# A change to a kernel

A Trainium2 kernel in raw Bass. Each change is traced through the code before it is run; then its result is given, and at the end why.

## The kernel

This version passes the check below. Parts that the changes do not touch are left out, as marked.

~~~python
from contextlib import ExitStack
import numpy as np
import concourse.bass as bass
from concourse import mybir
F32 = mybir.dt.float32
F32R = mybir.dt.float32r
I32 = mybir.dt.int32
U32 = mybir.dt.uint32
ALU = mybir.AluOpType
ACT = mybir.ActivationFunctionType
AX = mybir.AxisListType.X
B, T, D, S = 8, 100, 512, 722
DC = D // 128
E = 8
CAP = 256
PASSES = (2 * B * T + E * (CAP - 1)) // CAP
# ... lines 17 to 26 left out
EPS = 1e-5
NEG = -1.0e30
class Steps:
    def __init__(self, eng, sem, first=0):
        self.eng, self.sem, self.first, self.n = eng, sem, first, 0
    def note(self, ins):
        self.n += 1
        return ins.then_inc(self.sem, 1)
    def settle(self):
        self.eng.wait_ge(self.sem, self.first + self.n)
    def link(self, ins):
        self.note(ins)
        self.settle()
class Core:
    def __init__(self, nc, ctx, a):
        self.nc, self.ctx, self.a, self.sems = nc, ctx, a, []
        self.ps = ctx.enter_context(nc.psum_tensor("banks", [128, 8, 512], F32))
# ... lines 44 to 46 left out
        self.st = self.sb(ctx, "stats", [T, B, 6])
# ... lines 48 to 50 left out
        self.table = self.sb(ctx, "table", [1, 16], I32)
        self.rows = nc.dram_tensor("slot_rows", ((PASSES + 1) * CAP, D), F32, kind="Internal").ap()
        self.outs = nc.dram_tensor("slot_outs", (PASSES * CAP, D), F32, kind="Internal").ap()
    def sb(self, ctx, name, shape, dt=F32):
        return ctx.enter_context(self.nc.sbuf_tensor(name, shape, dt))
    def sem(self, name):
        self.sems.append(self.nc.alloc_semaphore(name=name))
        return self.sems[-1]
# ... lines 59 to 64 left out
def aggregate(k, own, st, mv, rs, var_ready, some=range(B)):
# ... lines 66 to 69 left out
    part = slice(some[0], some[-1] + 1)
    nc.vector.tensor_scalar(rs[:, part], mv[:, part, 1], EPS, None, ALU.add).then_inc(var_ready, 1)
def root(k, pool, rs, var_ready, rstd_ready, turn):
    pool.wait_ge(var_ready, turn)
    pool.tensor_tensor(rs, rs, k.nhalf[:, 0:rs.shape[1]], ALU.pow).then_inc(rstd_ready, 1)
def double_norm(k, dve, own, mv, rs, rs2, var_ready, rstd_ready):
# ... lines 76 to 78 left out
    nc.vector.tensor_scalar(rs2[:], rs2[:], EPS, None, ALU.add).then_inc(var_ready, 1)
# ... lines 80 to 83 left out
def attention_0(k):
    nc, a, ps = k.nc, k.a, k.ps
    with ExitStack() as c:
# ... lines 87 to 92 left out
        ctxT = [k.sb(c, f"a0_ctx{u}", [128, DC, T]) for u in range(2)]
# ... lines 94 to 98 left out
        P = [k.sb(c, f"a0_P{u}", [T, H0, T]) for u in range(2)]
        PT = [k.sb(c, f"a0_PT{u}", [T, H0, T]) for u in range(2)]
        yT = [k.sb(c, f"a0_yT{u}", [128, DC, T]) for u in range(2)]
        st = k.sb(c, "a0_st", [T, B, 6])
        mv = k.sb(c, "a0_mv", [T, B, 2])
        rs = k.sb(c, "a0_rs", [T, B])
        own_s, va, ri = k.sem("a0_stats_own"), k.sem("a0_variance"), k.sem("a0_rstd")
# ... lines 106 to 114 left out
        ctx_in = [k.sem(f"a0_ctx_in{u}") for u in range(2)]
# ... lines 116 to 121 left out
        own_v, own_a = k.sem("a0_dve_own"), k.sem("a0_act_own")
# ... lines 123 to 134 left out
        with nc.Block() as block:
            @block.sync
            def _(sp):
# ... lines 138 to 141 left out
                def load(b, u):
                    sp.wait_ge(m["v"], done_before(b))
                    src = a["ctxT"][bass.ds(b, 1)].rearrange("b (c p) s -> p (b c) s", p=128)
                    sp.dma_start(ctxT[u][:], src[:, :, 0:T]).then_inc(ctx_in[u], 16)
# ... lines 146 to 159 left out
            def _(pool):
# ... lines 161 to 178 left out
                pool.wait_ge(zeroed, 16 * (2 * PASSES + 1))
            @block.tensor
            def _(pe):
                for n in "t q kk v s y o".split():
                    pe.sem_inc(m[n], AHEAD)
                pe.wait_ge(made, 5)
                def turn(b, u, first=False):
                    pe.wait_ge(m["xn"], done(b))
                    if not first:
                        pe.wait_ge(pts, 4 * b - 3)
                    for cc in range(DC):
                        mm = nc.tensor.transpose(ps[:, 6, T * cc:T * cc + T],
                                                 xn[u][:, 128 * cc:128 * cc + 128], k.ident[0:T, 0:T])
                    mm.then_inc(m["t"], 1)
                def projections(b, u, first=False):
# ... lines 194 to 204 left out
                    pe.wait_ge(ctx_in[u], 8 * (b - u) + 16)
# ... lines 206 to 281 left out
            def _(dve):
                for n in "xn xT qs ks vs nm p os".split():
                    dve.sem_inc(m[n], AHEAD)
# ... lines 285 to 292 left out
                def normalise_rows(b, u):
                    dve.wait_ge(m["t"], done_before(b))
                    nc.vector.tensor_scalar(xn[u][:], at(k.x, b), at(mv, b)[:, 0:1], rs[:, bass.ds(b, 1)],
                                            ALU.subtract, ALU.mult).then_inc(m["xn"], 1)
# ... lines 297 to 300 left out
                def queries(b, u):
                    dve.wait_ge(m["q"], done(b))
                    nc.vector.tensor_tensor(qT[u][:], ps[:, 7, 0:DC * T].rearrange("p (c t) -> p c t", c=DC),
                                            bc(qb[:], T), ALU.add).then_inc(m["qs"], 1)
                def keys(b, u):
                    dve.wait_ge(m["kk"], done(b))
                    for r in range(4):
                        q = slice(32 * r, 32 * r + 32)
                        ins = nc.vector.tensor_tensor(kD[u][q, :, r, :],
                                                      ps[q, 4, 0:DC * T].rearrange("p (c t) -> p c t", c=DC),
                                                      bc(kb[q, :], T), ALU.add)
                    ins.then_inc(m["ks"], 1)
                def values(b, u):
                    dve.wait_ge(m["v"], done(b))
                    nc.vector.tensor_tensor(v[u][:], ps[0:T, 5, :], vb[:], ALU.add).then_inc(m["vs"], 1)
# ... lines 316 to 325 left out
                def normalise(b, u, own):
                    dve.wait_ge(m["e"], done(b))
                    own.link(nc.vector.reciprocal(rinv[:], sums[u][:]))
                    nc.vector.tensor_tensor(P[u][:], P[u][:], bc(rinv[:], T), ALU.mult).then_inc(m["p"], 1)
                def add_output(b, own):
# ... lines 331 to 333 left out
                    nc.vector.tensor_tensor(xb, xb, ob[:], ALU.add).then_inc(m["os"], 1)
                    dve.wait_ge(m["os"], done(b))
                    nc.vector.bn_stats(at(k.st, b), xb)
                def head():
                    own = Steps(dve, own_v)
                    dve.wait_ge(ri, 1)
# ... lines 340 to 347 left out
                    dve.wait_ge(ri, 2)
# ... lines 349 to 370 left out
            def _(act):
                act.sem_inc(m["e"], AHEAD)
                act.sem_inc(m["ys"], AHEAD)
                act.sem_inc(pts, 2)
                def exponents(b, u):
                    act.wait_ge(m["nm"], done(b))
                    act.wait_ge(m["p"], done_before(b))
                    for h in range(H0):
                        ins = nc.scalar.activation(P[u][:, h, :], P[u][:, h, :], ACT.Exp, bias=nmax[u][:, h:h + 1],
                                                   scale=HD0 ** -0.5, accum_out=sums[u][:, h:h + 1])
                    ins.then_inc(m["e"], 1)
# ... lines 382 to 395 left out
def route(k, layer, rows):
    nc, a, ps = k.nc, k.a, k.ps
    L = f"r{layer}_"
    with ExitStack() as c:
# ... lines 400 to 404 left out
        mv = k.sb(c, L + "mv", [T, B, 2])
        rs = k.sb(c, L + "rs", [T, B])
# ... lines 407 to 415 left out
        before = k.sb(c, L + "before", [T, B + 1, E])
# ... lines 417 to 419 left out
        passno = k.sb(c, L + "passno", [1, PASSES + 1, E])
        tf = k.sb(c, L + "tf", [1, 16])
        w_in = k.sem(L + "w_in")
        made = k.sem(L + "const")
        norm = k.sem(L + "rows_ready")
        t_done, x_done = k.sem(L + "transposed"), [k.sem(f"{L}xT_ready{u}") for u in range(2)]
# ... lines 426 to 432 stand in the diff
            def _(sp):
                sp.dma_start(wg[:], a[f"Wg{layer}"].rearrange("(c p) e -> p c e", p=128)).then_inc(w_in, 16)
                if layer == 0:
# ... lines 436 to 439 left out
            def _(pool):
# ... lines 441 to 443 left out
                pool.iota(passno[:], pattern=[[1, PASSES + 1], [0, E]], base=0, channel_multiplier=0,
                          allow_small_or_imprecise_dtypes=True).then_inc(made, 1)
                pool.wait_ge(made, 3)
                pool.affine_select(out=upper[:], in_=ones[:], compare_op=ALU.is_gt, fill=0.0,
                                   base=0, pattern=[[1, T]], channel_multiplier=-1).then_inc(made, 1)
# ... lines 449 to 454 stand in the diff
                    pe.wait_ge(norm, b + 1)
                    if b >= 4:
                        pe.wait_ge(x_done[b % 2], b // 2 - 1)
# ... lines 458 to 467 left out
                mm.then_inc(lg, 1)
# ... lines 469 to 474 left out
            def _(dve):
                own = Steps(dve, own_v)
                aggregate(k, own, k.st, mv, rs, va)
                dve.wait_ge(ri, 1)
                if layer == 0:
                    double_norm(k, dve, own, mv, rs, rs2, va, ri)
# ... lines 481 to 483 left out
                for b in range(B):
                    nc.vector.tensor_scalar(rows[:, b, :], k.x[:, b, :], mv[:, b, 0:1], scale[:, b:b + 1],
                                            ALU.subtract, ALU.mult).then_inc(norm, 1)
                if layer == 0:
                    dve.wait_ge(w_in, 64)
                for b in range(1, B, 2):
                    dve.wait_ge(t_done, b + 1)
                    if layer == 0:
                        for cc in range(DC):
                            ins = nc.vector.tensor_scalar(xT[:, b, cc, :], ps[:, b % 4, T * cc:T * cc + T],
                                                          gam[:, cc:cc + 1], bet[:, cc:cc + 1], ALU.mult, ALU.add)
                    else:
                        ins = nc.vector.tensor_copy(xT[:, b].rearrange("p c t -> p (c t)"), ps[:, b % 4, 0:DC * T])
                    ins.then_inc(x_done[1], 1)
# ... lines 498 to 504 left out
                dve.wait_ge(lg, 1)
                dve.wait_ge(made, 4)
                logits = ps[0:T, 4, 0:B * E].rearrange("p (b e) -> p b e", e=E)
                if layer == 0:
                    own.link(nc.vector.tensor_tensor(pr[:], logits, bg[:].unsqueeze(1).broadcast_to([T, B, E]), ALU.add))
                    own.link(nc.vector.tensor_reduce(sm[:], pr[:], AX, ALU.max))
                    nc.vector.tensor_tensor(pr[:], pr[:], bc(sm[:], E), ALU.subtract).then_inc(ex, 1)
# ... lines 512 to 517 left out
                for j in range(2):
# ... lines 519 to 522 left out
                    own.link(nc.vector.tensor_tensor(k.oh[j][:], bc(sm[:], E),
                                                     rev[:].unsqueeze(1).broadcast_to([T, B, E]), ALU.is_equal))
                    if j == 0:
                        own.link(nc.vector.scalar_tensor_tensor(out=pr[:], in0=k.oh[0][:], scalar=-3.0e38, in1=pr[:],
                                                                op0=ALU.mult, op1=ALU.add))
                nc.vector.tensor_tensor(sel[:], k.oh[0][:], k.oh[1][:], ALU.add).then_inc(sel_r, 1)
                if layer == 0:
                    own.link(nc.vector.tensor_tensor(sm[:], m1[:, 0, :], m1[:, 1, :], ALU.add))
                    own.link(nc.vector.tensor_scalar(sm[:], sm[:], 1e-8, None, ALU.add))
                    own.link(nc.vector.reciprocal(sm[:], sm[:]))
                    for j in range(2):
                        own.note(nc.vector.tensor_tensor(k.wt[:, j, :], m1[:, j, :], sm[:], ALU.mult))
                else:
                    nc.vector.tensor_tensor(sm[:], m1[:, 1, :], m1[:, 0, :], ALU.subtract).then_inc(ex, 1)
                    dve.wait_ge(exd, 1)
                    own.link(nc.vector.tensor_scalar(rs[:], sm[:], 1.0, None, ALU.add))
                    own.link(nc.vector.reciprocal(k.wt[:, 0, :], rs[:]))
                    own.note(nc.vector.tensor_tensor(k.wt[:, 1, :], k.wt[:, 0, :], sm[:], ALU.mult))
                own.note(nc.vector.memset(before[:, 0, :], 0.0))
                own.note(nc.vector.memset(start[:, 0:1], 0.0))
                own.link(nc.vector.memset(npass[:], 0.0))
                dve.wait_ge(cnt, 1)
                for b in range(B):
                    own.link(nc.vector.tensor_tensor(before[:, b + 1, :], before[:, b, :], ps[0:T, 6, E * b:E * b + E],
                                                     ALU.add))
                for n in range(-(-B * T // CAP)):
                    own.link(nc.vector.scalar_tensor_tensor(out=npass[:], in0=before[:, B, :], scalar=float(n * CAP),
# ... lines 550 to 555 stand in the diff
                own.link(nc.vector.tensor_tensor(pr[:], pr[:], ps[0:T, 5, 0:B * E].rearrange("p (b e) -> p b e", e=E),
                                                 ALU.add))
                for j in range(2):
# ... lines 559 to 572 stand in the diff
                    act.wait_ge(w_in, 64)
                for b in range(0, B, 2):
                    act.wait_ge(t_done, b + 1)
                    if layer == 0:
                        for cc in range(DC):
                            ins = nc.scalar.activation(xT[:, b, cc, :], ps[:, b % 4, T * cc:T * cc + T], ACT.Identity,
                                                       bias=bet[:, cc:cc + 1], scale=gam[:, cc:cc + 1])
                    else:
                        ins = nc.scalar.copy(xT[:, b].rearrange("p c t -> p (c t)"), ps[:, b % 4, 0:DC * T])
                    ins.then_inc(x_done[0], 1)
# ... lines 583 to 587 left out
def experts(k, layer, rows_in, s1=None):
    nc, a, ps = k.nc, k.a, k.ps
    L = f"e{layer}_"
    gated = layer == 1
    FG = 2 if gated else 4
    NB = 4 * FG
# ... lines 594 to 600 left out
    with ExitStack() as c:
# ... lines 602 to 605 left out
        xf = k.sb(c, L + "xf", [128, DC, CAP])
# ... lines 607 to 619 left out
        t_done, xf_v, xf_a = k.sem(L + "transposed"), k.sem(L + "xf_dve"), k.sem(L + "xf_act")
# ... lines 621 to 631 left out
        with nc.Block() as block:
            @block.sync
            def _(sp):
# ... lines 635 to 660 left out
                if s1 is not None:
                    for n in range(s1.AHEAD):
                        sp.dma_start(s1.ahead(n), s1.chunk(a, n)).then_inc(ahead, 16)
                    sp.dma_start(s1.gam[:], a["ln_g"]).then_inc(ahead, 16)
                    sp.dma_start(s1.bet[:], a["ln_b"]).then_inc(ahead, 16)
                    sp.wait_ge(ahead, 64)
            @block.gpsimd
            def _(pool):
# ... lines 669 to 674 left out
                pool.sem_inc(y_free, 1)
                with pool.Fori(0, n) as j:
# ... lines 677 to 681 left out
                    pool.sem_inc(y_free, 1)
            @block.tensor
            def _(pe):
                n = pe.value_load(last, min_val=LEAST, max_val=PASSES)
                pe.sem_inc(t_done, 1)
                pe.sem_inc(up_done, USED)
                pe.sem_inc(out_done, USED)
                def turn(j):
                    pe.wait_ge(x_in, j * 16 + 16)
                    pe.wait_ge(xf_v, j + 1)
                    pe.wait_ge(xf_a, j + 1)
                    for s in range(2):
                        for cc in range(DC):
                            mm = nc.tensor.transpose(ps[:, 6 + s, 128 * cc:128 * cc + 128],
                                                     xs[:, s, 128 * cc:128 * cc + 128], k.ident[:])
                    mm.then_inc(t_done, 1)
# ... lines 698 to 734 left out
            def _(dve):
                n = dve.value_load(last, min_val=LEAST, max_val=PASSES)
                dve.sem_inc(xf_v, 1)
                dve.sem_inc(xl_done, 1)
                dve.sem_inc(lo_done, Q)
                dve.sem_inc(h_done, 4)
                dve.sem_inc(y_v, 1)
                if gated:
                    dve.sem_inc(f_done, 4)
# ... lines 744 to 750 left out
                def rows(j):
                    dve.wait_ge(t_done, j + 2)
                    dve.wait_ge(xl_done, j + 1)
                    if gated:
                        ins = nc.vector.tensor_copy(xf[:, :, 0:128], ps[:, 6, :].rearrange("p (c t) -> p c t", c=DC))
                    else:
                        for cc in range(DC):
                            ins = nc.vector.tensor_scalar(xf[:, cc, 0:128], ps[:, 6, 128 * cc:128 * cc + 128],
                                                          gam[:, cc:cc + 1], bet[:, cc:cc + 1], ALU.mult, ALU.add)
                    ins.then_inc(xf_v, 1)
                def rows_low(j):
                    dve.wait_ge(xh_done, j + 1)
                    nc.vector.tensor_tensor(xl[:], xf[:], xh[:].bitcast(F32), ALU.subtract).then_inc(xl_done, 1)
# ... lines 764 to 767 left out
                with dve.Fori(0, n) as j:
                    for kb in range(NB):
                        dve.wait_ge(out_done, NB * j + USED + kb - 3)
                        if gated:
                            dve.wait_ge(a_done, NB * j + kb + 1 + 2)
                            nc.vector.tensor_tensor(hf[kb % 4][:], gt[kb % 2][:], ps[:, 2 + kb % 2, 0:CAP],
                                                    ALU.mult).then_inc(f_done, 1)
# ... lines 775 to 777 left out
                        nc.vector.tensor_tensor(hl[kb % 4][:], hf[kb % 4][:], hh[kb % 4][:].bitcast(F32),
                                                ALU.subtract).then_inc(h_done, 1)
# ... lines 780 to 788 left out
            def _(act):
                n = act.value_load(last, min_val=LEAST, max_val=PASSES)
                act.sem_inc(xf_a, 1)
                act.sem_inc(y_a, 1)
                if gated:
                    act.sem_inc(a_done, 2)
                else:
                    act.sem_inc(f_done, 4)
                    act.wait_ge(c_in, 48)
                def high(j, g, i):
                    q = g * CH + i
                    act.wait_ge(w_in[q], j * 16 + 16)
                    act.wait_ge(out_done if i == OUT else up_done, NB * j + 4 * g + 4)
                    nc.scalar.copy(hi[g % 2][i][:], raw[q % RAW][:]).then_inc(hi_done, 1)
                def rows(j):
                    act.wait_ge(t_done, j + 2)
                    act.wait_ge(xl_done, j + 1)
                    if gated:
                        ins = nc.scalar.copy(xf[:, :, 128:256], ps[:, 7, :].rearrange("p (c t) -> p c t", c=DC))
                    else:
                        for cc in range(DC):
                            ins = nc.scalar.activation(xf[:, cc, 128:256], ps[:, 7, 128 * cc:128 * cc + 128],
                                                       ACT.Identity, bias=bet[:, cc:cc + 1], scale=gam[:, cc:cc + 1])
                    ins.then_inc(xf_a, 1)
                def rows_high(j):
                    act.wait_ge(xf_v, j + 2)
                    act.wait_ge(xf_a, j + 2)
                    act.wait_ge(up_done, NB * j + USED)
                    nc.scalar.copy(xh[:], xf[:]).then_inc(xh_done, 1)
                for i in range(CH):
                    high(0, 0, i)
                rows(0)
                rows_high(0)
                with act.Fori(0, n) as j:
                    e = 0 if gated else act.value_load(k.table[0:1, bass.ds(j, 1)], min_val=0, max_val=E - 1)
                    for kb in range(NB):
# ... lines 825 to 832 left out
                        for dj, g, i in next_chunks(kb):
                            high(j + dj, g, i)
                        if kb == NB - 3:
                            rows(j + 1)
                    rows_high(j + 1)
                    act.wait_ge(out_done, NB * j + USED + NB)
                    act.wait_ge(y_free, j + 1)
                    nc.scalar.copy(y[:, 1, :], ps[:, 5, :]).then_inc(y_a, 1)
# ... lines 841 to 846 stand in the diff
        dT = k.sb(c, L + "dT", [T + E, B, T])
        w8 = k.sb(c, L + "w8", [T, 2, B, E])
        lg = k.sb(c, L + "lg", [T, D])
        lb = k.sb(c, L + "lb", [T, D])
        z = k.sb(c, L + "z", [T, B, D])
        mv = k.sb(c, L + "mv", [T, B, 2])
        rs = k.sb(c, L + "rs", [T, B])
# ... lines 854 to 856 left out
        dr, added = k.sem(L + "diagonals"), k.sem(L + "added")
        own_v = k.sem(L + "dve_own")
        fin, stored = k.sem(L + "out_ready"), k.sem(L + "stored")
        va, ri = k.sem(L + "variance"), k.sem(L + "rstd")
        with nc.Block() as block:
            @block.sync
            def _(sp):
                if layer == 0:
                    sp.dma_start(y[T:T + E, 1], a["b2"].unsqueeze(1).broadcast_to([E, B, D])).then_inc(c_in, 16)
                else:
                    sp.dma_start(lg[:], a["gam1"].partition_broadcast(T)).then_inc(c_in, 16)
# ... lines 868 to 873 left out
            def _(pool):
                for b in range(B):
                    for j in range(2):
                        pool.indirect_dma_start(out=y[0:T, j, b, :], out_offset=None, in_=k.outs[:, :],
# ... lines 878 to 884 stand in the diff
                    for b in range(B):
                        pe.wait_ge(dr, b + 1)
                        mm = nc.tensor.transpose(ps[0:T + E, b // 4, T * (b % 4):T * (b % 4) + T], dg[:, 1, b, :],
                                                 k.ident[0:T, 0:T])
# ... lines 889 to 891 left out
                for b in range(B):
# ... lines 893 to 896 left out
                    nc.tensor.matmul(ps[0:T, b, :], *second, start=False, stop=True).then_inc(added, 1)
            @block.vector
            def _(dve):
                own = Steps(dve, own_v)
                if layer == 0:
                    for j in range(2):
                        own.note(nc.vector.tensor_tensor(w8[:, j], k.oh[j][:], bc(k.wt[:, j, :], E), ALU.mult))
                    own.settle()
                    own.link(nc.vector.tensor_tensor(dg[:, 1, :, T:T + E], w8[:, 0], w8[:, 1], ALU.add))
                for b in range(B):
                    for j in range(2):
                        ins = nc.vector.tensor_scalar(dg[:, j, b, 0:T], k.ident[0:T, 0:T], k.wt[:, j, b:b + 1], None,
                                                      ALU.mult)
                    ins.then_inc(dr, 1)
                if layer == 0:
                    dve.wait_ge(wt, 1)
                    for g in range(2):
                        ins = nc.vector.tensor_copy(dT[:, 4 * g:4 * g + 4, :].rearrange("p b t -> p (b t)"),
                                                    ps[0:T + E, g, 0:4 * T])
                    ins.then_inc(wc, 1)
                if layer == 0:
                    for b in range(B):
                        dve.wait_ge(added, b + 1)
                        own.link(nc.vector.tensor_tensor(k.x[:, b, :], k.x[:, b, :], ps[0:T, b, :], ALU.add))
                        nc.vector.bn_stats(k.st[:, b, :], k.x[:, b, :])
                else:
# ... lines 923 to 939 stand in the diff
    AHEAD = 2
    def __init__(self, k, ctx):
        nc = k.nc
        self.q = nc.dram_tensor("own_q", (2, B, 128, IC, T), F32, kind="Internal").ap()
        self.kk = nc.dram_tensor("own_k", (2, B, 128, IC, T), F32, kind="Internal").ap()
        self.v = nc.dram_tensor("own_v", (B, T, INNER), F32, kind="Internal").ap()
        self.wo = k.sb(ctx, "a1_wo", [128, IC, D])
        self.gam = k.sb(ctx, "a1_gam", [128, DC])
# ... lines 948 to 953 stand in the diff
    def chunk(a, n):
        w, first = [(a["Wq"], 0), (a["Wkv"], 0), (a["Wkv"], INNER), (a["Wm"], 0)][n // 2]
        first += 512 * (n % 2)
        return w[:, first:first + 512].rearrange("(c p) n -> p c n", p=128)
def project(k, s1):
    nc, a, ps = k.nc, k.a, k.ps
    N = 4 * T
    with ExitStack() as c:
        CHUNKS = 8
        later = [k.sb(c, f"p_raw{n}", [128, DC, 512]) for n in range(4)]
        raw = [s1.ahead(n) if n < s1.AHEAD else later[n % 4][:] for n in range(CHUNKS)]
# ... lines 965 to 967 left out
        xf = k.sb(c, "p_xf", [128, DC, B * T])
# ... lines 969 to 973 left out
        scale = (HD1 ** -0.5, 1.0)
        mv = k.sb(c, "p_mv", [T, B, 2])
        rs = k.sb(c, "p_rs", [T, B])
# ... lines 977 to 990 stand in the diff
            def _(sp):
                sp.sem_inc(st_free, 2)
                for n in range(s1.AHEAD, CHUNKS):
# ... lines 994 to 999 stand in the diff
                root(k, pool, rs2[:], va, ri, 2)
                for t, n in ((s1.q, 0), (s1.kk, 1)):
                    for i in range(2):
                        for half in range(2):
# ... lines 1004 to 1010 stand in the diff
                            pool.sem_inc(st_free, 1)
                for n in range(2):
                    for b in range(B):
                        u = b % 2
                        pool.wait_ge(v_st[u], 4 * n + b // 2 + 1)
                        pool.dma_start(s1.v[b][:, 512 * n:512 * n + 512], vst[u][:]).then_inc(v_out[u], 16)
                for u in range(2):
                    pool.wait_ge(v_out[u], 16 * B)
# ... lines 1019 to 1033 stand in the diff
                        for half in range(2):
                            if t == 0 and i == 0:
# ... lines 1036 to 1043 stand in the diff
                                for n, (w, x, cc) in enumerate(terms):
                                    mm = nc.tensor.matmul(ps[:, m, 0:N], w[:, cc, 128 * m:128 * m + 128],
# ... lines 1046 to 1051 stand in the diff
                        if n == 0 and b < 4:
                            pe.wait_ge(st_lo, 4 + 32 - 3 + b)
                        else:
                            pe.wait_ge(v_st[b % 2], 4 * n + b // 2 - 1)
                        terms = [(x, w, cc) for cc in range(DC)
                                 for x, w in ((xh, hi[n]), (xh, lo[n]), (xl, hi[n]))]
                        for q, (x, w, cc) in enumerate(terms):
# ... lines 1059 to 1070 left out
            def _(dve):
                own = Steps(dve, own_v)
                dve.sem_inc(st_lo, 4)
                aggregate(k, own, k.st, mv, rs, va)
                dve.wait_ge(ri, 1)
                double_norm(k, dve, own, mv, rs, rs2, va, ri)
                def low_of(n, dst, top):
                    dve.wait_ge(hi_done, n + 1)
                    nc.vector.tensor_tensor(dst, raw[n],
                                            top.bitcast(F32), ALU.subtract).then_inc(lo_done, 1)
                def rows_low(b):
                    dve.wait_ge(xh_r, b + 1)
                    nc.vector.tensor_tensor(xl[:, :, T * b:T * b + T], xf[:, :, T * b:T * b + T],
                                            xh[:, :, T * b:T * b + T].bitcast(F32), ALU.subtract).then_inc(xl_r, 1)
# ... lines 1085 to 1091 stand in the diff
                    if b >= 2:
                        dve.wait_ge(t_done, b - 1)
                    nc.vector.tensor_scalar(xn[b % 2][:], k.x[:, b, :], mv[:, b, 0:1], rs2[:, b:b + 1],
                                            ALU.subtract, ALU.mult).then_inc(xn_r, 1)
                    if b >= 1:
                        rows_scaled(b - 1)
                    if b >= 2:
                        rows_low(b - 2)
                    if b == 4:
                        low_of(0, lo[0][:], hi[0][:])
                rows_scaled(B - 1)
                rows_low(B - 2)
                rows_low(B - 1)
                for t in range(2):
                    for i in range(2):
                        for half in range(2):
                            for m in range(4):
                                job = 8 * i + 4 * half + m
                                dve.wait_ge(st_hi, 16 * t + job + 1)
                                nc.vector.scalar_tensor_tensor(
                                    out=stl[half][:, :, m, :], in0=ps[:, m, 0:N].rearrange("p (b t) -> p b t", t=T),
                                    scalar=scale[t], in1=sth[half][:, :, m, :].bitcast(F32),
                                    op0=ALU.mult, op1=ALU.subtract).then_inc(st_lo, 1)
                            if half == 0:
                                if i == 0:
                                    low_of(2 * t + 1, lo[1][:], hi[1][:])
                                else:
# ... lines 1119 to 1134 stand in the diff
                    act.wait_ge(xf_v, b + 1)
                    nc.scalar.copy(xh[:, :, T * b:T * b + T], xf[:, :, T * b:T * b + T]).then_inc(xh_r, 1)
                    if b == 0:
                        nc.scalar.copy(hi[0][:], raw[0]).then_inc(hi_done, 1)
                def high(n, dst):
                    if n >= s1.AHEAD:
                        act.wait_ge(w_in[n], 16)
                    nc.scalar.copy(dst, raw[n]).then_inc(hi_done, 1)
                for t in range(2):
                    for i in range(2):
                        for half in range(2):
                            act.wait_ge(st_free, 4 * t + 2 * i + half + 1)
                            for m in range(4):
                                job = 8 * i + 4 * half + m
                                act.wait_ge(pj, 16 * t + job + 8 + 1)
                                nc.scalar.activation(sth[half][:, :, m, :], ps[:, m, 0:N].rearrange("p (b t) -> p b t", t=T),
                                                     ACT.Identity, scale=scale[t]).then_inc(st_hi, 1)
                            if half == 0:
                                if i == 0:
                                    act.wait_ge(pj, 16 * t + 8)
                                    high(2 * t + 1, hi[1][:])
                                else:
                                    act.wait_ge(pj, 16 * t + 16)
                                    high(2 * t + 2, hi[0][:])
# ... lines 1159 to 1168 stand in the diff
def attend(k, s1):
    nc, a, ps = k.nc, k.a, k.ps
    NB = len(MB)
    NV = 2 * NB
    ORDER = [(0, 0), (1, 0), (0, 1), (1, 1)] + [(nb, g) for nb in range(2, NB) for g in range(2)]
    FINAL = [max(n for n in range(NV) if ORDER[n][0] == nb) for nb in range(NB)]
    MIDDLE = {0: 0, 1: 2, 2: 3, 3: 5, 4: 7, 5: 9, 6: 11}
    END = {0: 1, 2: 4, 3: 6, 4: 8, 5: 10}
    SPLIT = {0: (1, 2), 1: (1, 3), 2: (1, 4), 3: (1, 5), 6: (2, 0), 7: (2, 1)}
    WIDE = [(0, 512), (512, KEYS - 512)]
# ... lines 1179 to 1185 stand in the diff
        kT = [k.sb(c, f"a1_kT{u}", [128, 2, KEYS], F32R) for u in range(SLOTS)]
        v = [k.sb(c, f"a1_v{u}", [128, len(KB1), INNER]) for u in range(2)]
        P = [k.sb(c, f"a1_P{u}", [T, KEYS]) for u in range(4)]
        PT = [k.sb(c, f"a1_PT{u}", [128, len(KB1), T]) for u in range(4)]
# ... lines 1190 to 1195 left out
        craw_in = [k.sem(f"a1_craw_in{u}") for u in range(3)]
# ... lines 1197 to 1202 left out
        ri, pn, pt = k.sem("a1_rinv"), k.sem("a1_prob"), k.sem("a1_prob_turned")
# ... lines 1204 to 1206 left out
        od, os_, own_v = k.sem("a1_o"), k.sem("a1_added"), k.sem("a1_dve_own")
# ... lines 1208 to 1224 left out
        with nc.Block() as block:
            @block.sync
            def _(sp):
                def context(b, nb):
                    b, nb = b + nb // NB, nb % NB
                    if type(b) is int and b >= B:
                        return
                    first, size = MB[nb][0] - T, MB[nb][1]
                    after(sp, cl_done, NB * b + nb - 2)
                    src = a["ctxT"][bass.ds(b, 1)].rearrange("b (c p) s -> p (b c) s", p=128)
                    sp.dma_start(craw[nb % 3][:, :, 0:size], src[:, :, first:first + size])\
                        .then_inc(craw_in[nb % 3], 16)
                def own(b, m):
# ... lines 1238 to 1242 left out
                    for two in range(2):
                        r = slice(64 * two, 64 * two + 64)
                        sp.dma_start(qD[s][r, :, two, :].bitcast(F32),
                                     s1.q[:, bass.ds(b, 1), r, m, :].rearrange("n b p t -> p (n b) t"))\
                            .then_inc(qk_in[s], 16)
                    sp.dma_start(kT[s][:, :, 0:T].bitcast(F32),
                                 s1.kk[:, bass.ds(b, 1), :, m, :].rearrange("n b p t -> p (n b) t"))\
                        .then_inc(qk_in[s], 16)
                def own_values(b, u):
# ... lines 1252 to 1259 stand in the diff
                own_values(0, 0)
                own_values(1, 1)
                sp.dma_start(s1.wo[:], a["Wo"].rearrange("(c p) n -> p c n", p=128)).then_inc(o_in, 16)
                sp.dma_start(bo[:], a["bo"].partition_broadcast(T)).then_inc(o_in, 16)
                for nb in range(3, NB + 4):
                    context(0, nb)
                def step(b, u, m, left):
                    if left >= 0:
                        own(b, m + SLOTS - 1)
                    if m in SPLIT and left >= SPLIT[m][0]:
                        context(b + SPLIT[m][0], SPLIT[m][1] + 2)
# ... lines 1271 to 1278 left out
            def _(pe):
                def values(b, n, bank):
                    nb, g = ORDER[n]
                    size = MB[nb][1]
                    pe.wait_ge(cl_done, NB * b + nb + 1)
                    terms = [(x, w, cc) for cc in range(DC) for x, w in
                             ((ch[nb % 3], s1.wm[0]), (ch[nb % 3], s1.wm[1]), (cl[nb % 3], s1.wm[0]))]
# ... lines 1286 to 1316 left out
                def turn(p, m, two):
                    h = 2 * p + two
                    pe.wait_ge(pn, h + 1)
                    after(pe, pt_v, h)
                    after(pe, pt_a, h)
                    for n, (first, size) in enumerate(KB1):
                        mm = nc.tensor.transpose(ps[0:size, 4 + n // 5, T * (n % 5):T * (n % 5) + T],
                                                 P[(2 * m + two) % 4][:, first:first + size], k.ident[0:T, 0:T])
                    mm.then_inc(pt, 1)
# ... lines 1326 to 1386 left out
            def copy_values(eng, copy, done, b, u, n, bank):
                nb, g = ORDER[n]
                size = MB[nb][1]
                eng.wait_ge(val, NV * b + n + 1)
                copy(v[u][0:size, 1 + nb, 512 * g:512 * g + 512], ps[0:size, bank, :]).then_inc(done, 1)
# ... lines 1392 to 1399 left out
            def _(dve):
                dve.sem_inc(os_, 1)
                def split(b, nb):
                    b, nb = b + nb // NB, nb % NB
                    size = MB[nb][1]
                    dve.wait_ge(ch_done, NB * b + nb + 1)
                    nc.vector.tensor_tensor(cl[nb % 3][:, :, 0:size], craw[nb % 3][:, :, 0:size],
                                            ch[nb % 3][:, :, 0:size].bitcast(F32), ALU.subtract).then_inc(cl_done, 1)
# ... lines 1408 to 1410 left out
                def keys(p, m):
                    s = m % SLOTS
                    dve.wait_ge(th, p + 1)
                    nc.vector.tensor_tensor(kT[s][:, 1, T:KEYS], two_banks(4)[:, 0:S],
                                            kT[s][:, 0, T:KEYS].bitcast(F32), ALU.subtract).then_inc(tl, 1)
# ... lines 1416 to 1420 left out
                def normalise(p, m, two):
                    h = 2 * m + two
                    dve.wait_ge(ex, 2 * p + two + 1)
                    nc.vector.reciprocal(rinv[:, h:h + 1], sums[:, h:h + 1]).then_inc(ri, 1)
                    dve.wait_ge(ri, 2 * p + two + 1)
# ... lines 1426 to 1431 left out
                def step(b, u, m, left):
# ... lines 1433 to 1453 left out
                    if m == 1 and exists(p - 2):
                        xb = at(k.x, b - 1)
                        dve.wait_ge(od, b)
                        nc.vector.tensor_tensor(xb, xb, ps[0:T, 6, :], ALU.add).then_inc(own_v, 1)
                        dve.wait_ge(own_v, b)
                        nc.vector.tensor_tensor(xb, xb, bo[:], ALU.add).then_inc(os_, 1)
# ... lines 1460 to 1465 left out
            def _(act):
                act.sem_inc(ys, 2)
                def split(b, nb):
                    b, nb = b + nb // NB, nb % NB
                    size = MB[nb][1]
                    act.wait_ge(craw_in[nb % 3], 32 * b + 16 * (nb // 3) + 16)
                    pb, pn_ = (b, nb - 3) if nb >= 3 else (b - 1, nb + 3)
                    after(act, val, NV * pb + FINAL[pn_] + 1)
                    nc.scalar.copy(ch[nb % 3][:, :, 0:size], craw[nb % 3][:, :, 0:size]).then_inc(ch_done, 1)
# ... lines 1475 to 1514 left out
def build(nc, a):
    with ExitStack() as ctx:
        k = Core(nc, ctx, a)
        def routed(layer, s1=None):
# ... lines 1519 to 1526 left out
        with ExitStack() as shared:
            s1 = Attention1(k, shared)
# ... lines 1529 to 1570 left out
~~~

## The check

Each version is built for the chip and then run in the instruction-level simulator with its race detector on. The run must end, and the outputs must be finite and agree with the reference within bounds. A version can fail by a data race, a semaphore race, a deadlock, NaN or inf, wrong values, a read of memory that it has not written, or a refusal by the build. The simulator fills memory that was never written with NaN and refuses most reads of bytes that still belong to an earlier tile.

## Change 1, to the kernel above

~~~diff
--- before.py
+++ after.py
@@ -426,7 +426,7 @@
         lg = k.sem(L + "logits")
         ex, exd = k.sem(L + "exp_asked"), k.sem(L + "exp_done")
         sel_r, cnt = k.sem(L + "chosen"), k.sem(L + "counted")
-        own_v = k.sem(L + "dve_own")
+        own_v, own_p, started = k.sem(L + "dve_own"), k.sem(L + "pool_own"), k.sem(L + "first_passes")
         va, ri = k.sem(L + "variance"), k.sem(L + "rstd")
         with nc.Block() as block:
             @block.sync
@@ -449,6 +449,16 @@
                 root(k, pool, rs[:], va, ri, 1)
                 if layer == 0:
                     root(k, pool, rs2[:], va, ri, 2)
+                own = Steps(pool, own_p)
+                own.note(pool.memset(tf[:], 0.0))
+                pool.wait_ge(started, 1)
+                for half in (4, 2, 1):
+                    own.link(pool.tensor_tensor(passno[:, :, 0:half], passno[:, :, 0:half],
+                                                passno[:, :, half:2 * half], ALU.add))
+                own.link(pool.tensor_copy(tf[:, 0:PASSES + 1], passno[:, :, 0]))
+                own.link(pool.tensor_scalar(tf[:], tf[:], float(E - 1), None, ALU.min))
+                own.link(pool.tensor_copy(tf[:, 15:16], start[0:1, E:E + 1]))
+                own.link(pool.tensor_copy(k.table[:], tf[:]))
             @block.tensor
             def _(pe):
                 for b in range(B):
@@ -550,6 +560,8 @@
                                                             in1=npass[:], op0=ALU.is_gt, op1=ALU.add))
                 for e in range(E):
                     own.link(nc.vector.tensor_tensor(start[:, e + 1:e + 2], start[:, e:e + 1], npass[:, e:e + 1], ALU.add))
+                nc.vector.tensor_tensor(passno[:], passno[:], start[0:1, 1:E + 1].unsqueeze(1)
+                                        .broadcast_to([1, PASSES + 1, E]), ALU.is_ge).then_inc(started, 1)
                 own.link(nc.vector.scalar_tensor_tensor(out=pr[:], in0=start[:, 0:E].unsqueeze(1).broadcast_to([T, B, E]),
                                                         scalar=float(CAP), in1=before[:, 0:B, :],
                                                         op0=ALU.mult, op1=ALU.add))
@@ -559,14 +571,6 @@
                     own.link(nc.vector.tensor_tensor(t1[:], pr[:], k.oh[j][:], ALU.mult))
                     own.link(nc.vector.tensor_reduce(slotf[:, j, :], t1[:], AX, ALU.add))
                 own.note(nc.vector.tensor_copy(k.slot[:], slotf[:]))
-                own.link(nc.vector.tensor_tensor(passno[:], passno[:],
-                                                 start[0:1, 1:E + 1].unsqueeze(1).broadcast_to([1, PASSES + 1, E]), ALU.is_ge))
-                own.note(nc.vector.memset(tf[:], 0.0))
-                own.settle()
-                own.link(nc.vector.tensor_reduce(tf[:, 0:PASSES + 1], passno[:], AX, ALU.add))
-                own.link(nc.vector.tensor_scalar(tf[:], tf[:], float(E - 1), None, ALU.min))
-                own.link(nc.vector.tensor_copy(tf[:, 15:16], start[0:1, E:E + 1]))
-                own.link(nc.vector.tensor_copy(k.table[:], tf[:]))
             @block.scalar
             def _(act):
                 if layer == 0:
@@ -841,6 +845,7 @@
 def combine(k, layer):
     nc, a, ps = k.nc, k.a, k.ps
     L = f"c{layer}_"
+    EARLY = B - 2
     with ExitStack() as c:
         y = k.sb(c, L + "y", [T + E, 2, B, D])
         dg = k.sb(c, L + "dg", [T, 2, B, T + E])
@@ -878,7 +883,8 @@
                                                 in_offset=bass.IndirectOffsetOnAxis(ap=k.slot[:, j, b:b + 1], axis=0))\
                             .then_inc(y_in[b], 16)
                 if layer == 1:
-                    root(k, pool, rs[:], va, ri, 1)
+                    root(k, pool, rs[:, 0:EARLY], va, ri, 1)
+                    root(k, pool, rs[:, EARLY:B], va, ri, 2)
             @block.tensor
             def _(pe):
                 if layer == 0:
@@ -923,17 +929,18 @@
                     dve.wait_ge(c_in, 32)
                     for b in range(B):
                         own.note(nc.vector.tensor_tensor(k.x[:, b, :], k.x[:, b, :], lb[:], ALU.add))
+                    for n, part in enumerate((slice(0, EARLY), slice(EARLY, B))):
+                        for b in range(B)[part]:
+                            dve.wait_ge(added, b + 1)
+                            own.link(nc.vector.bn_stats(k.st[:, b, :], ps[0:T, b, :]))
+                            own.link(nc.vector.bn_aggr(mv[:, b, :], k.st[:, b, :]))
+                            own.note(nc.vector.scalar_tensor_tensor(out=z[:, b, :], in0=ps[0:T, b, :],
+                                                                    scalar=mv[:, b, 0:1], in1=lg[:],
+                                                                    op0=ALU.subtract, op1=ALU.mult))
+                        own.settle()
+                        nc.vector.tensor_scalar(rs[:, part], mv[:, part, 1], EPS, None, ALU.add).then_inc(va, 1)
                     for b in range(B):
-                        dve.wait_ge(added, b + 1)
-                        own.link(nc.vector.bn_stats(k.st[:, b, :], ps[0:T, b, :]))
-                        own.link(nc.vector.bn_aggr(mv[:, b, :], k.st[:, b, :]))
-                        own.note(nc.vector.scalar_tensor_tensor(out=z[:, b, :], in0=ps[0:T, b, :],
-                                                                scalar=mv[:, b, 0:1], in1=lg[:],
-                                                                op0=ALU.subtract, op1=ALU.mult))
-                    own.settle()
-                    nc.vector.tensor_scalar(rs[:], mv[:, :, 1], EPS, None, ALU.add).then_inc(va, 1)
-                    dve.wait_ge(ri, 1)
-                    for b in range(B):
+                        dve.wait_ge(ri, 1 if b < EARLY else 2)
                         nc.vector.scalar_tensor_tensor(out=k.x[:, b, :], in0=z[:, b, :], scalar=rs[:, b:b + 1],
                                                        in1=k.x[:, b, :], op0=ALU.mult, op1=ALU.add).then_inc(fin, 1)
 class Attention1:
@@ -948,6 +955,7 @@
         self.bet = k.sb(ctx, "a1_bet", [128, DC])
     def context_weights(self, k, ctx):
         self.wm = [k.sb(ctx, f"a1_wm{n}", [128, DC, INNER], F32R) for n in range(2)]
+        self.craw = [k.sb(ctx, f"a1_craw{u}", [128, DC, 128]) for u in range(3)]
     def ahead(self, n):
         return self.wo[:, 4 * n:4 * n + 4, :]
     @staticmethod
@@ -977,14 +985,16 @@
         rs2 = k.sb(c, "p_rs2", [T, B])
         va, ri, own_v = k.sem("p_variance"), k.sem("p_rstd"), k.sem("p_dve_own")
         xn_r, t_done = k.sem("p_xn_ready"), k.sem("p_transposed")
-        xf_v = k.sem("p_xf_dve")
+        xf_v, ctx_in = k.sem("p_xf_dve"), k.sem("p_ctx_in")
         xf_r, xh_r, xl_r = k.sem("p_xf"), k.sem("p_xh"), k.sem("p_xl")
         w_in = [k.sem(f"p_w_in{n}") for n in range(8)]
         hi_done, lo_done = k.sem("p_hi_done"), k.sem("p_lo_done")
         pj, st_hi, st_lo = k.sem("p_projected"), k.sem("p_staged_hi"), k.sem("p_staged_lo")
         st_out, st_free = k.sem("p_stored"), k.sem("p_stage_free")
         v_st, v_out = [k.sem(f"p_v_staged{u}") for u in range(2)], [k.sem(f"p_v_stored{u}") for u in range(2)]
-        def out_of(t, pair, g, i, half):
+        def row_bank(b, cc):
+            return 4 + 2 * (b % 2) + cc // 2
+        def out_of(t, pair, i, half):
             return t[pair, 4 * half:4 * half + 4, :, 4 * i:4 * i + 4, :].rearrange("b p m t -> p b (m t)")
         with nc.Block() as block:
             @block.sync
@@ -994,6 +1004,10 @@
                     if n >= s1.AHEAD + 4:
                         sp.wait_ge(lo_done, n - 3)
                     sp.dma_start(raw[n], s1.chunk(a, n)).then_inc(w_in[n], 16)
+                for nb in range(3):
+                    sp.dma_start(s1.craw[nb][:], a["ctxT"][0].rearrange("(c p) s -> p c s", p=128)
+                                 [:, :, 128 * nb:128 * nb + 128]).then_inc(ctx_in, 16)
+                sp.wait_ge(ctx_in, 48)
             @block.gpsimd
             def _(pool):
                 root(k, pool, rs[:], va, ri, 1)
@@ -1004,7 +1018,7 @@
                             g = 4 * n + 2 * i + half
                             pool.wait_ge(st_lo, 4 * g + 4 + 4)
                             for pair, tile in ((0, sth), (1, stl)):
-                                pool.dma_start(out_of(t, pair, g, i, half),
+                                pool.dma_start(out_of(t, pair, i, half),
                                                tile[half][:].bitcast(F32).rearrange("p b m t -> p b (m t)"))\
                                     .then_inc(st_out, 16)
                             pool.wait_ge(st_out, 32 * (g + 1))
@@ -1019,15 +1033,17 @@
             @block.tensor
             def _(pe):
                 pe.sem_inc(pj, 8)
-                for b in range(B):
+                def turn(b):
                     pe.wait_ge(xn_r, b + 1)
-                    if b >= 4:
-                        pe.wait_ge(xf_r, b - 3)
-                        pe.wait_ge(xf_v, b - 3)
+                    if b >= 2:
+                        pe.wait_ge(xf_r, b - 1)
+                        pe.wait_ge(xf_v, b - 1)
                     for cc in range(DC):
-                        mm = nc.tensor.transpose(ps[:, 4 * (cc // 2) + b % 4, T * cc:T * cc + T],
+                        mm = nc.tensor.transpose(ps[:, row_bank(b, cc), T * cc:T * cc + T],
                                                  xn[b % 2][:, 128 * cc:128 * cc + 128], k.ident[0:T, 0:T])
                     mm.then_inc(t_done, 1)
+                for b in range(4):
+                    turn(b)
                 for t in range(2):
                     for i in range(2):
                         pe.wait_ge(lo_done, 2 * t + i + 1)
@@ -1036,8 +1052,6 @@
                                 pe.wait_ge(xl_r, 4 * half + 4)
                             for m in range(4):
                                 job = 8 * i + 4 * half + m
-                                if t == 0 and job < 4:
-                                    pe.wait_ge(xf_r, 4 + m + 1)
                                 pe.wait_ge(st_lo, 16 * t + job + 1)
                                 terms = [(w, x, cc) for cc in range(DC)
                                          for w, x in ((hi[i], xh), (hi[i], xl), (lo[i], xh))]
@@ -1046,6 +1060,8 @@
                                                           x[:, cc, N * half:N * half + N],
                                                           start=n == 0, stop=n == len(terms) - 1)
                                 mm.then_inc(pj, 1)
+                                if t == 0 and job < 4:
+                                    turn(4 + job)
                 for n in range(2):
                     pe.wait_ge(lo_done, 4 + n + 1)
                     for b in range(B):
@@ -1085,7 +1101,7 @@
                 def rows_scaled(b):
                     dve.wait_ge(t_done, b + 1)
                     for cc in range(DC // 2, DC):
-                        ins = nc.vector.tensor_scalar(xf[:, cc, T * b:T * b + T], ps[:, 4 + b % 4, T * cc:T * cc + T],
+                        ins = nc.vector.tensor_scalar(xf[:, cc, T * b:T * b + T], ps[:, row_bank(b, cc), T * cc:T * cc + T],
                                                       s1.gam[:, cc:cc + 1], s1.bet[:, cc:cc + 1], ALU.mult, ALU.add)
                     ins.then_inc(xf_v, 1)
                 for b in range(B):
@@ -1119,16 +1135,16 @@
                                     low_of(2 * t + 2, lo[0][:], hi[0][:])
                 run = staged_v(dve, nc.vector.tensor_copy, 1)
                 low_of(5, lo[1][:], hi[1][:])
+                low_of(6, s1.wm[1][:, :, 0:512], s1.wm[0][:, :, 0:512])
                 run(0)
-                low_of(6, s1.wm[1][:, :, 0:512], s1.wm[0][:, :, 0:512])
+                low_of(7, s1.wm[1][:, :, 512:1024], s1.wm[0][:, :, 512:1024])
                 run(1)
-                low_of(7, s1.wm[1][:, :, 512:1024], s1.wm[0][:, :, 512:1024])
             @block.scalar
             def _(act):
                 for b in range(B):
                     act.wait_ge(t_done, b + 1)
                     for cc in range(DC // 2):
-                        ins = nc.scalar.activation(xf[:, cc, T * b:T * b + T], ps[:, b % 4, T * cc:T * cc + T],
+                        ins = nc.scalar.activation(xf[:, cc, T * b:T * b + T], ps[:, row_bank(b, cc), T * cc:T * cc + T],
                                                    ACT.Identity, bias=s1.bet[:, cc:cc + 1], scale=s1.gam[:, cc:cc + 1])
                     ins.then_inc(xf_r, 1)
                     act.wait_ge(xf_r, b + 1)
@@ -1159,10 +1175,10 @@
                 run = staged_v(act, nc.scalar.copy, 0)
                 act.wait_ge(pj, 8 + 32)
                 high(5, hi[1][:])
+                high(6, s1.wm[0][:, :, 0:512])
                 run(0)
-                high(6, s1.wm[0][:, :, 0:512])
+                high(7, s1.wm[0][:, :, 512:1024])
                 run(1)
-                high(7, s1.wm[0][:, :, 512:1024])
 def after(eng, sem, n):
     if type(n) is not int or n > 0:
         eng.wait_ge(sem, n)
@@ -1179,7 +1195,7 @@
     SLOTS = 4
     assert KEYS - 512 >= 256 and len(MIDDLE) + len(END) == NV
     with ExitStack() as c:
-        craw = [k.sb(c, f"a1_craw{u}", [128, DC, 128]) for u in range(3)]
+        craw = s1.craw
         ch = [k.sb(c, f"a1_ch{u}", [128, DC, 128], F32R) for u in range(3)]
         cl = [k.sb(c, f"a1_cl{u}", [128, DC, 128], F32R) for u in range(3)]
         qD = [k.sb(c, f"a1_qD{u}", [128, 2, 2, T], F32R) for u in range(SLOTS)]
@@ -1252,8 +1268,8 @@
                     after(sp, yd, IC * (b - 1))
                     sp.dma_start(v[u][0:T, 0, :], s1.v[bass.ds(b, 1)].rearrange("b t n -> t (b n)"))\
                         .then_inc(v_in[u], 16)
-                for nb in range(3):
-                    context(0, nb)
+                for u in range(3):
+                    sp.sem_inc(craw_in[u], 16)
                 sp.wait_ge(made, SLOTS)
                 for m in range(SLOTS - 1):
                     own(0, m)
~~~

### Trace

1. The hunks, in order.
- route semaphores: `own_p` and `started` are added.
- route pool: the tail that fills `tf` and `k.table` moves to GpSimd.
- route DVE: `is_ge` on `passno` moves up and increments `started`; the old tail goes.
- combine: `EARLY = B - 2`; layer 1's `rs` is made in two parts, with `va` and `ri` reaching 2.
- Attention1: `craw` (3 × [128, 4, 128] F32) is allocated in `context_weights`; attend uses it.
- project set-up: `ctx_in`, `row_bank`, and `out_of` without `g`.
- project sync: three loads of ctxT into `s1.craw`.
- project PE: `turn(b)` uses banks 4 to 7; rows 4 to 7 are turned after jobs 0 to 3.
- project DVE and ACT: reads use `row_bank`; `high` and `low_of` 6 and 7 move earlier.
- attend sync: `sem_inc(craw_in[u], 16)` replaces three loads.

2. Route tail, values. PASSES = (1600 + 2040) // 256 = 14, so `passno` is [1, 15, 8] and `tf` is [1, 16]. Halves 4, 2, 1 fold columns 4:8, 2:4 and 1:2 into column 0, giving the sum of eight that the reduce gave. Column 15 is overwritten after the min, as before. `own.note(memset)` is count 1 and the first link waits for 2, so `tf` is cleared before the copy. Every later operation is linked. All operands are in SBUF on partition 0, so GpSimd may take them.

3. Route tail, ordering. Does pool read `start` or `passno` too early? The DVE linked every `start` addition before the `is_ge`, and `is_ge` itself increments `started`, on which pool waits. The iota of `passno` lies behind `dve.wait_ge(made, 4)`. The suspicion closes on `pool.wait_ge(started, 1)`.

4. `own.note(nc.vector.tensor_copy(k.slot[:], slotf[:]))` is now the last DVE instruction, and the settle after it is gone. Who orders later readers of `k.slot`? The passing project ended its DVE stream with an unwaited `low_of(7, ...)` into `s1.wm`, which PE reads in attend. PE's own waits there reach only `lo_done` 6. A block's end likely orders compute writes across engines, and the same boundary would cover `k.slot`.

5. combine, layer 1. `slice(0, 6)` covers b = 0..5 and `slice(6, 8)` covers 6 and 7. For b = 0 the wait is `added` ≥ 1, then statistics, aggregate and `z`; `own.settle()` precedes the `rs[:, 0:6]` write. Pool's first root waits `va` ≥ 1, its second `va` ≥ 2, and it slices `nhalf` to 6 and 2 columns. DVE's write of columns 6:8 is disjoint from pool's 0:6. The last loop waits `ri` 1 for b = 0..5 and 2 for b = 6, 7. This closes on `dve.wait_ge(ri, 1 if b < EARLY else 2)`.

6. Space in project, in bytes per partition. From printed shapes and uses: `x` 16384, ident 512, stats 192, `wo` 16384, `wm` 32768, `later` 32768, `xf`/`xh`/`xl` 38400, two `hi` and two `lo` 32768, staging tiles 25600, two `vst` 4096, two `xn` 4096. That is 203968. With `craw` at 6144 it is 210112, and small tensors add about 1 KB. The Trainium skill's SBUF page gives about 208 KiB usable, 212992 bytes. It fits as far as these shapes show; some allocation lines are left out.

7. Context loads. In project, block nb is columns 128·nb to 128·nb+127, completed by `sp.wait_ge(ctx_in, 48)`. Attend takes `MB[nb][0] - T` and `MB[nb][1]`; MB is left out, so agreement of the offsets stays open. ACT's first wait per slot is `craw_in` ≥ 16, met by the `sem_inc`. The later load of nb = 3 waits `cl_done` ≥ 1, which follows that split. Counts stay consistent. The skill's DMA rules say a DMA semaphore must be 0 at first DMA use, and here it is 16; the printed code does not show whether the check enforces this, so it remains a minor doubt.

8. Project banks. b = 0 puts cc 0, 1 in bank 4 and cc 2, 3 in bank 5; b = 1 uses 6 and 7; b = 2 returns to 4 and 5. ACT reads the bank of cc 0, 1 and DVE that of cc 2, 3. `turn(2)` waits `xf_r` ≥ 1 and `xf_v` ≥ 1, which is row 0 read by both. Jobs use banks 0 to 3, away from these. No bank is overwritten early.

9. Project order: can PE reach `turn(4)`? PE runs `turn(0)` to `turn(3)`, so `t_done` reaches 4. Then for t = 0, i = 0 it waits `lo_done` ≥ 1, and at half 0 `pe.wait_ge(xl_r, 4 * half + 4)`, which is `xl_r` ≥ 4. `turn(4 + job)` comes only after job 0's matmuls, hence after that wait.

10. DVE by hand.
- b = 3: waits `t_done` ≥ 2, writes xn for row 3, `rows_scaled(2)` waits `t_done` ≥ 3, then `rows_low(1)`; `xl_r` goes to 2.
- b = 4: waits `t_done` ≥ 3, writes xn for row 4, `rows_scaled(3)` waits `t_done` ≥ 4 (met), then `rows_low(2)`; `xl_r` goes to 3. `low_of(0)` sets `lo_done` to 1.
- b = 5: waits `t_done` ≥ 4 (met), writes xn for row 5, then `rows_scaled(4)` executes `dve.wait_ge(t_done, b + 1)`, which is `t_done` ≥ 5.

`rows_low(3)`, the fourth increment of `xl_r`, comes after `rows_scaled(4)` in this same iteration.

11. The cycle. DVE needs `t_done` = 5 from `turn(4)`. PE issues `turn(4)` only after `xl_r` ≥ 4. `xl_r` = 4 comes only from `rows_low(3)`, behind DVE's blocked wait. Is there a head start on either semaphore? The printed `sem_inc` calls in project are `st_free` 2, `pj` 8, `st_lo` 4 and `st_free` 1, none on `t_done` or `xl_r`. ACT only follows: its row 4 also waits `t_done` ≥ 5. Before the change PE turned all eight rows ahead of any job, so `t_done` rose to 5 without `xl_r`.

12. Remaining hunk. `low_of(6)` and `high(6)` before `run(0)`: raw 6 is loaded after `lo_done` ≥ 3, reached in the projections, and `wm` has no other printed user in project. It adds no fault of its own.

13. Forecast. The cycle of step 11 is made of in-order waits on two engines and holds on every schedule, with PE at `xl_r` 4 and DVE at `t_done` 5. The doubts over `craw_in` and MB concern attend, which is never reached. A build refusal for space could come first, and step 6 makes it unlikely. A deadlock in project is forecast.

Verdict before the run: it deadlocks (chance of passing: 3 in 100).

### Result

The version deadlocked.

~~~text
DeadlockException: Deadlock detected!
simulate(): machine quiescent with 19 timeline(s) still parked — deadlock:
  core 0 I-2831: parked on SemWait { wait: SyncWait { sync_type: semaphore, id: 119, ant_name: Some("p_lo_done"), wait_mode: sem_ge_imm, wait_value: Some(3), wait_reg: None }, receive_overhead_ns: 0 }
  core 0 I-2845: parked on SemWait { wait: SyncWait { sync_type: semaphore, id: 122, ant_name: Some("p_staged_lo"), wait_mode: sem_ge_imm, wait_value: Some(8), wait_reg: None }, receive_overhead_ns: 8 }
  core 0 I-2947: parked on SemWait { wait: SyncWait { sync_type: semaphore, id: 109, ant_name: Some("p_xl"), wait_mode: sem_ge_imm, wait_value: Some(4), wait_reg: None }, receive_overhead_ns: 12 }
  core 0 I-3658: parked on SemWait { wait: SyncWait { sync_type: semaphore, id: 104, ant_name: Some("p_transposed"), wait_mode: sem_ge_imm, wait_value: Some(5), wait_reg: None }, receive_overhead_ns: 7 }
[cut]
~~~

## Trying a fix

Steps 10 and 11 found this fault: `p_xl` at 4 is PE's wait before job 0, and `p_transposed` at 5 is the wait for `turn(4)`. The repair must issue `rows_low(3)` before `rows_scaled(4)`; reordering DVE keeps PE's interleaving.

~~~diff
--- before.py
+++ after.py
@@ -1110,8 +1110,8 @@
                     nc.vector.tensor_scalar(xn[b % 2][:], k.x[:, b, :], mv[:, b, 0:1], rs2[:, b:b + 1],
                                             ALU.subtract, ALU.mult).then_inc(xn_r, 1)
+                    if b >= 2:
+                        rows_low(b - 2)
                     if b >= 1:
                         rows_scaled(b - 1)
-                    if b >= 2:
-                        rows_low(b - 2)
                     if b == 4:
                         low_of(0, lo[0][:], hi[0][:])
~~~

At b = 5, `rows_low(3)` needs only `xh_r` 4, which rests on row 3 and `rows_scaled(3)` of the previous iteration. So `xl_r` reaches 4, job 0 runs and `turn(4)` follows; rows 5 to 7 advance likewise, and `xl_r` reaches 8 before job 4. No count or tile changes. The remaining risk is a fault in attend, first reached now: the preset `craw_in` and the left-out MB offsets. Chance of passing: 85 in 100.

The patched version passed the check.

The run confirms that the swap breaks the cycle, and the check found no second fault behind it; the patched version was not run on a chip. It cures the fault and keeps the interleaved turns. `rows_scaled(b - 1)` now stands behind the `xh_r` wait of row b - 2. "must issue `rows_low(3)` before `rows_scaled(4)`" is too strong: calling `turn(4)` on PE before the `xl_r` wait would also break it.

## Why change 1 failed

The deciding rule comes from the code: waits on one engine's stream run in order, so neither engine can reach the increment that the other awaits. Before the change, PE turned all eight rows ahead of its first `xl_r` wait, and that protected DVE's order. A chip would hang too: the Trainium skill's page on debugging hangs lists unsatisfiable semaphore waits as a cause (not run).

The trace in hindsight. The forecast was right by the true cause; steps 9 to 11 decided it. PASSES 14, the sum 210112, and `xl_r` at 2 after b = 3 and 3 after b = 4 hold when recounted.

Step 6 rested partly on left-out shapes, step 3 on left-out `made` increments, step 4 on an inferred ordering at a block's end, step 7 on the unprinted MB.

Reaching simulation settles the space doubt. The patched version keeps the `craw_in` head start, the context offsets and the `k.slot` copy without a settle, and passes, so the check accepts them; that says nothing of a chip.

To carry over. When an engine's early work is deferred behind its later jobs, as the PE transposes of rows 4 to 7 were here, list what those jobs wait for and check that the producing engine does not first wait, in its own program order, on the deferred work, directly or through another engine.
